# A change to a kernel

A Trainium2 kernel in raw Bass for eight cores. Each change is traced through the code before it is run; then its result is given, and at the end why.

## The inputs

From the reference program:

~~~python
kernel_name = 'mk_prb_d1_jaxref_1024_83de8c'
def setup_inputs(seed: int = 0):
    np.random.seed(seed)
    _w = jnp.asarray
    def _L0_attn_setup():
        import jax, jax.numpy as jnp
        import numpy as np
        DIM = 1024
        HEADS = 16
        HIDDEN = 2048
        EPS = 1e-06
        def _rmsnorm(x, scale):
            norm = jnp.linalg.norm(x, axis=-1, keepdims=True)
            return x * (scale * (x.shape[-1] ** 0.5 + EPS) / norm)
        key = jax.random.key(seed)
        ks = jax.random.split(key, 8)
        B, N, C = (4, 4096, DIM)
        s = 0.02
        return {'x': jax.random.normal(ks[0], (B, N, C), dtype=jnp.float32), 'scale1': jnp.ones((C,), jnp.float32), 'scale2': jnp.ones((C,), jnp.float32), 'gamma': jnp.ones((C,), jnp.float32), 'qkv_w': jax.random.normal(ks[1], (3 * C, C), jnp.float32) * s, 'proj_w': jax.random.normal(ks[2], (C, C), jnp.float32) * s, 'proj_b': jnp.zeros((C,), jnp.float32), 'conv1_w': jax.random.normal(ks[3], (HIDDEN, C), jnp.float32) * s, 'conv1_b': jnp.zeros((HIDDEN,), jnp.float32), 'conv2_w': jax.random.normal(ks[4], (C, HIDDEN), jnp.float32) * s, 'conv2_b': jnp.zeros((C,), jnp.float32)}
    _L0_attn_in = _L0_attn_setup()
    def _L0_ffn_setup():
        import jax, jax.numpy as jnp
        import numpy as np
        BLOCK = 16
        _GRID = jnp.array([0.0, 0.5, 1.0, 1.5, 2.0, 3.0, 4.0, 6.0], dtype=jnp.float32)
        _MID = jnp.array([0.25, 0.75, 1.25, 1.75, 2.5, 3.5, 5.0], dtype=jnp.float32)
        def fp4_quant_dequant(x):
            shape = x.shape
            xb = x.reshape(shape[:-1] + (shape[-1] // BLOCK, BLOCK))
            scale = jnp.max(jnp.abs(xb), axis=-1, keepdims=True) / 6.0
            scale = jnp.maximum(scale, jnp.float32(1e-12))
            xn = xb / scale
            idx = jnp.searchsorted(_MID, jnp.abs(xn))
            q = _GRID[idx] * jnp.sign(xn) * scale
            return q.reshape(shape)
        def fp4_linear(x, w):
            xq = fp4_quant_dequant(x)
            wq = fp4_quant_dequant(w)
            return jnp.einsum('bsk,nk->bsn', xq, wq)
        key = jax.random.key(seed)
        k1, k2, k3, k4 = jax.random.split(key, 4)
        H, I = (1024, 2816)
        x = jax.random.normal(k1, (4, 4096, H), dtype=jnp.float32)
        w_gate = jax.random.normal(k2, (I, H), dtype=jnp.float32) * 0.02
        w_up = jax.random.normal(k3, (I, H), dtype=jnp.float32) * 0.02
        w_down = jax.random.normal(k4, (H, I), dtype=jnp.float32) * 0.02
        return {'x': x, 'w_gate': w_gate, 'w_up': w_up, 'w_down': w_down}
    _L0_ffn_in = _L0_ffn_setup()
    _d = {
        "L0_attn_x": _L0_attn_in["x"],
        "L0_attn_scale1": _L0_attn_in["scale1"],
        "L0_attn_scale2": _L0_attn_in["scale2"],
        "L0_attn_gamma": _L0_attn_in["gamma"],
        "L0_attn_qkv_w": _L0_attn_in["qkv_w"],
        "L0_attn_proj_w": _L0_attn_in["proj_w"],
        "L0_attn_proj_b": _L0_attn_in["proj_b"],
        "L0_attn_conv1_w": _L0_attn_in["conv1_w"],
        "L0_attn_conv1_b": _L0_attn_in["conv1_b"],
        "L0_attn_conv2_w": _L0_attn_in["conv2_w"],
        "L0_attn_conv2_b": _L0_attn_in["conv2_b"],
        "L0_ffn_w_gate": _L0_ffn_in["w_gate"],
        "L0_ffn_w_up": _L0_ffn_in["w_up"],
        "L0_ffn_w_down": _L0_ffn_in["w_down"],
    }
    _x0 = _d["L0_attn_x"]
    _d["L0_attn_x"] = jax.random.normal(jax.random.fold_in(jax.random.key(seed), 1), (2, 8192, 1024), dtype=_x0.dtype)
    del _x0
    return _d
~~~

## The kernel

This version passes the check below. Parts that the changes do not touch are left out, as marked.

~~~python
import numpy as np
import ml_dtypes
from contextlib import ExitStack
import concourse.bass as bass
import concourse.mybir as mybir
from concourse.bass_utils import run_bass_kernel_spmd
F32 = mybir.dt.float32
BF16 = mybir.dt.bfloat16
AF = mybir.ActivationFunctionType
ALU = mybir.AluOpType
AX = mybir.AxisListType
BF = ml_dtypes.bfloat16
C = 1024
HID = 2048
IFF = 2816
NH = 16
QB = 16
SC6 = (1.0 + 2.0 ** -22) / 6.0
P22 = 2.0 ** 22
M22 = 1.5 * 2.0 ** 22
SB_LO = 16512
SB_HI = 229344
NSLOT = 4
SLOTB = 8704
OG0 = 12
class Waits:
    def __init__(self, engine):
        self.engine = engine
        self.seen = {}
    def wait_ge(self, sem, value):
        if self.seen.get(sem.num, 0) < value:
            self.engine.wait_ge(sem, value)
            self.seen[sem.num] = value
class Item:
    def __init__(self, kind, r, beat):
        self.kind = kind
        self.r = r
        self.beat = beat
def stat_beat(p):
    return p - 2 if p < 6 else 2 * p - 8
def rstd_beat(p):
    return stat_beat(p) + (0 if p < 6 else 1)
def norm_beat(n):
    p = n // 2
    return rstd_beat(p) + 1 + (n % 2 if p >= 6 else 0)
# ... lines 46 to 78 left out
    for b, (kind, a) in enumerate(beats):
# ... lines 80 to 116 left out
def build_nc(S_batch, S_core):
    nc = bass.Bass('TRN2', target_bir_lowering=False)
    NGO = S_core // 512
    T_own = S_core // 128
    T_all = S_batch // 128
    NW = IFF // 128
    def din(name, shape, dt=F32):
        return nc.dram_tensor(name, shape, dt, kind='ExternalInput').ap()
    def dtmp(name, shape, dt):
        return nc.dram_tensor(name, shape, dt, kind='Internal').ap()
# ... lines 127 to 142 left out
    d_y = nc.dram_tensor('y', [S_core, C], F32, kind='ExternalOutput').ap()
# ... lines 144 to 154 left out
    NB = len(beats)
    first_beat = {}
    for b, (kind, a) in enumerate(beats):
# ... lines 158 to 178 left out
        if it.kind not in 'hx':
# ... lines 180 to 184 left out
        if it.kind in 'gudxhp':
# ... lines 186 to 190 left out
        it.before = 16 * uses[it.slot]
# ... lines 192 to 197 left out
    for kind, a in beats:
# ... lines 199 to 202 left out
    hitem = {a: item_of['h', a] for a in unit_order}
    c1_order = [6, 7, 0, 1, 2, 3, 4, 5]
    fold_st = ([6, 7, 8, 9] * 2 + [0, 1, 2, 3, 4, 5, 6, 7]
               + [2, 3, 4, 5] * 2 + [4, 5] * 4)
    fold_before = [max([e for e in range(f) if fold_st[e] == fold_st[f]], default=None)
                   for f in range(32)]
    fold_use = [sum(fold_st[e] == fold_st[f] for e in range(f + 1)) for f in range(32)]
    fold_last = [max(f for f in range(32) if fold_st[f] == k) for k in range(10)]
    fold_loads, fold_ops = {}, {}
    b = first_beat['unit']
    for at_load, at_op, f0, f1 in [(b - 8, b - 4, 0, 4), (b - 4, b, 4, 8), (b, b + 1, 8, 12),
                                   (b, b + 2, 12, 16), (b + 2, b + 3, 16, 20)] + [
                                       (b + 3 + k, b + 4 + k, 20 + 2 * k, 22 + 2 * k)
                                       for k in range(6)]:
        fold_loads.setdefault(at_load, []).extend(range(f0, f1))
        fold_ops.setdefault(at_op, []).extend(range(f0, f1))
    es = ExitStack()
    def sem(name):
        return es.enter_context(nc.semaphore(name=name))
    def sems(name, n):
        return [sem(f'{name}{i}') for i in range(n)]
# ... lines 224 to 227 left out
    L_const = sems('l_const', 5)
# ... lines 229 to 238 left out
    L_cw = sems('l_cw', 10)
# ... lines 240 to 252 left out
    A_ksq = sem('a_ksq')
    A_kphi = sem('a_kphi')
    A_v = sem('a_v')
# ... lines 256 to 260 left out
    A_tr = sem('a_tr')
# ... lines 262 to 270 left out
    V_nmr = sem('v_nmr')
    V_own = sem('v_own')
    V_wk = sem('v_wk')
    V_wv = sem('v_wv')
    V_tr = sem('v_tr')
    V_c1 = sem('v_c1')
    V_max = sem('v_max')
    V_scl = sem('v_scl')
    V_inv = sem('v_inv')
    V_u = sem('v_u')
    V_t = sem('v_t')
    V_r = sem('v_r')
    V_kv = sem('v_kv')
# ... lines 284 to 296 left out
    P_k = sem('p_k')
    P_v = sem('p_v')
    P_q = sem('p_q')
# ... lines 300 to 302 left out
    P_pj = sem('p_pj')
# ... lines 304 to 308 left out
    B = [es.enter_context(nc.psum_tensor(f'ps{i}', [128, 512], F32)) for i in range(8)]
    def at(name, shape, dt, off):
        n = 4 if dt == F32 else 2
        for s in shape[1:]:
            n *= s
        assert SB_LO + off + n <= SB_HI, (name, SB_LO + off + n - SB_HI)
        return nc.alloc_sbuf_tensor_at(name, shape, dt, offset=SB_LO + off)
    cur = [0]
    def lin(name, shape, dt):
        n = 4 if dt == F32 else 2
        for s in shape[1:]:
            n *= s
        t = at(name, shape, dt, cur[0])
        cur[0] += (n + 31) // 32 * 32
        return t
    s1c = lin('s1sb', [128, 8], F32)
    s2c = lin('s2sb', [128, 8], F32)
# ... lines 326 to 344 left out
    KB = 1024
# ... lines 346 to 355 left out
        for kc in range(8):
# ... lines 357 to 377 left out
    RG = (112, 64)
    ring = [[[at(f'rg{s}_{m}_{kc}', [128, 512], BF16, A0 + (RG[s] + m * 8 + kc) * KB)
              for kc in range(8)] for m in range(2)] for s in range(2)]
    c1 = [at(f'c1_{kc}', [128, HID], BF16, A0 + (32 + 4 * kc) * KB) for kc in range(8)]
# ... lines 382 to 385 left out
    cst = [at(f'cst{i}', [128, C], F32, A0 + (136 + 4 * i if i < 6 else 40 + 4 * i) * KB)
           for i in range(10)]
# ... lines 388 to 395 left out
           for s in range(2)]
    yo = [at(f'yo{i}', [128, C], F32, SLOT0 + i * 4096) for i in range(4)]
    def blk(ap):
        return ap.rearrange("p (a b) -> p a b", b=QB)
    def width(occ):
        return 512 if occ < 5 else 256
    def kv_bank(t, k):
        return (0, 1, 2, 3, 7)[(4 * t + k) % 5]
    def q_bank(n):
        return (2, 3, 1, 0)[n % 4] if n < 8 else 6 + n % 2
    P_own = OG0 * 2
    stats_of = {}
    for p in range(2, T_all // 2):
        stats_of.setdefault(stat_beat(p), []).append(p)
# ... lines 410 to 415 left out
    def n_rstd(p):
        return p + 1 + max(0, p + 1 - P_own)
# ... lines 418 to 421 left out
    NQ = 8 * NGO
    def sync_program(engine):
        sp = Waits(engine)
        def x_load(n):
            if n >= 6:
                sp.wait_ge(A_norm, n - 5)
                if n - 6 >= T_all - T_own:
                    sp.wait_ge(A_xn, n - 5 - (T_all - T_own))
            engine.dma_start(xb[n % 6][:], d_x[n * 128:(n + 1) * 128, :]
                             ).then_inc(L_x[n % 6], 16)
        def xT_load(n):
            sp.wait_ge(A_norm, n + 1)
            if n >= 16:
                sp.wait_ge(P_v, 2 * (n - 16) + 2)
            elif n >= 8:
                sp.wait_ge(V_wv, 8)
            else:
                sp.wait_ge(G_row, 2)
                sp.wait_ge(P_tr, 4)
            engine.dma_start(xT[(n // 4) % 4][:, :, (n % 4) * 128:(n % 4 + 1) * 128],
                             xn1[n % 4][:], transpose=True).then_inc(L_xn[n % 4], 16)
        def xo_load(t):
            if t >= 4:
                sp.wait_ge(L_oa[t % 4], 16 * (t // 4))
            else:
                sp.wait_ge(P_v, 2 * T_all)
            engine.dma_start(xo[t % 4][:],
                             d_x[OG0 * 512 + t * 128:OG0 * 512 + (t + 1) * 128, :]
                             ).then_inc(L_xo[t % 4], 16)
        def ring_load(occ, kcs):
            s, w = occ % 2, width(occ)
            for r in range(occ * 4, occ * 4 + w // 128):
                for k in 'gu':
                    it = item_of[k, r]
                    sp.wait_ge(L_st[it.slot], it.store)
            if occ == 0:
                sp.wait_ge(A_norm, T_all)
            elif occ == 1:
                sp.wait_ge(V_c1, 16)
            else:
                sp.wait_ge(P_up, pair0[occ - 1, 0])
            for kc in kcs:
                for m, dq in enumerate((d_wgq, d_wuq)):
                    engine.dma_start(ring[s][m][kc][:, 0:w],
                                     dq[occ * 512:occ * 512 + w, kc * 128:(kc + 1) * 128],
                                     transpose=True).then_inc(L_rg[s], 16)
        def xqT_load(kc):
            for t in range(T_own):
                it = item_of['x', t]
                sp.wait_ge(L_st[it.slot], it.store)
            sp.wait_ge(P_kv, T_all)
            for it in user[NSLOT:]:
                sp.wait_ge(L_st[it.slot], it.store)
            engine.dma_start(xqT[kc][:], d_xq[:, kc * 128:(kc + 1) * 128],
                             transpose=True).then_inc(L_xq, 16)
        def x2T_load(g):
            sp.wait_ge(L_xn2[0], 16 * (2 * g + 2))
            sp.wait_ge(L_xn2[1], 16 * (2 * g + 2))
            if g:
                sp.wait_ge(P_c1, 16 * g)
            else:
                sp.wait_ge(P_pj, 2 * 4)
            for kc in range(8):
                engine.dma_start(x2T[kc][:],
                                 d_xn2[g * 512:(g + 1) * 512, kc * 128:(kc + 1) * 128],
                                 transpose=True).then_inc(L_x2T, 16)
        def wd_load(n0, n1):
            for n in range(n0, n1):
                hh, kc = n // 22, n % 22
                for r in range(11 * hh, 11 * hh + 11):
                    it = item_of['d', r]
                    sp.wait_ge(L_st[it.slot], it.store)
                engine.dma_start(wd[kc][hh][:],
                                 d_wdqT[hh * 512:(hh + 1) * 512, kc * 128:(kc + 1) * 128],
                                 transpose=True).then_inc(L_wd, 16)
        def hqT_load(g, k0, k1):
            for kc in range(k0, k1):
                occ = kc // 4
                us = [2 * g, 2 * g + 1] if occ < 5 else [g]
                for u in us:
                    sp.wait_ge(L_st[hitem[occ, u].slot], hitem[occ, u].store)
                if g >= 2:
                    sp.wait_ge(P_dn, 2 * (4 * (g - 2) + 4))
                engine.dma_start(hqT[g % 2][kc][:],
                                 d_hq[g * 512:(g + 1) * 512, kc * 128:(kc + 1) * 128],
                                 transpose=True).then_inc(L_hT[g % 2], 16)
        def cw_load(f):
            k = fold_st[f]
            if fold_before[f] is not None:
                e = fold_before[f]
                if e < 16:
                    sp.wait_ge(V_c1, e + 1)
                else:
                    sp.wait_ge(G_c2, e - 15)
            if k >= 6:
                sp.wait_ge(P_q, NQ)
            elif k == 0:
                sp.wait_ge(A_q, NQ)
            elif k == 1:
                sp.wait_ge(V_oz, NQ)
            elif k == 2:
                sp.wait_ge(L_xn2[0], 16 * (T_own // 2))
                sp.wait_ge(L_xn2[1], 16 * (T_own // 2))
            else:
                sp.wait_ge(V_xn2, T_own)
                sp.wait_ge(G_xo, T_own)
            if f < 16:
                kc = c1_order[f // 2]
                src = d_c1T[kc * 128:(kc + 1) * 128, (f % 2) * C:(f % 2 + 1) * C]
            else:
                src = d_c2T[(f - 16) * 128:(f - 15) * 128, :]
            engine.dma_start(cst[k][:], src).then_inc(L_cw[k], 16)
        x_load(0)
        x_load(1)
        for kc in (0, 2, 4, 6):
            engine.dma_start(stA[kc][:], d_qkvT[kc * 128:(kc + 1) * 128, C:2 * C]
                             ).then_inc(L_k[kc], 16)
        x_load(2)
        x_load(3)
        sp.wait_ge(L_v[5], 16)
        for n in range(4, 10):
            x_load(n)
        for b, (kind, a) in enumerate(beats):
            for f in fold_loads.get(b, []):
                cw_load(f)
            if kind == 'kv':
                for n in norms_of.get(b, []):
                    xT_load(n)
                    if n + 6 < T_all:
                        x_load(n + 6)
            elif kind == 'fin':
                for r in range(8):
                    it = item_of['p', r]
                    sp.wait_ge(L_st[it.slot], it.store)
                sp.wait_ge(P_k, 2 * T_all)
                for kc in range(8):
                    engine.dma_start(pj[kc][:], d_pjf[kc * 128:(kc + 1) * 128, :]
# ... lines 559 to 564 left out
                if 4 <= a + 2 < T_own:
                    xo_load(a + 2)
                if a < 4:
                    ring_load(0, (2 * a, 2 * a + 1))
                if a == 6:
                    x2T_load(0)
            elif kind == 'unit':
                occ, u = a
                if occ == 0 and u >= 2:
                    ring_load(1, range(2 * u - 4, min(2 * u - 2, 8)))
                if u == 0 and 1 <= occ <= 4:
                    ring_load(occ + 1, range(8))
                elif a == (5, 0):
                    sp.wait_ge(P_up, pair0[5, 0])
                    wd_load(0, 16)
                elif occ == 5:
                    sp.wait_ge(P_up, pair0[a])
                    hqT_load(0, 8 * u - 8, min(8 * u, 20))
                    if u == 3:
                        wd_load(16, 20)
            elif kind == 'conv2':
                if a % 4 == 0 and a // 4 + 1 < NGO:
                    x2T_load(a // 4 + 1)
            elif kind == 'drain' and a == 0:
                sp.wait_ge(P_up, n_pairs)
                wd_load(20, 44)
                sp.wait_ge(P_c1, 16 * NGO)
                hqT_load(0, 20, 22)
                hqT_load(1, 0, 22)
            elif kind == 'down':
# ... lines 595 to 599 left out
    def scalar_program(engine):
        ac = Waits(engine)
        def fold0(kc):
            ac.wait_ge(L_k[kc], 16)
            ac.wait_ge(L_const[0], 16)
            engine.activation(wq_[1, kc][:], stA[kc][:], AF.Copy, scale=s1c[:, kc:kc + 1]
                              ).then_inc(A_fold0, 1)
# ... lines 607 to 622 left out
        def norm(n):
            ac.wait_ge(V_nmr, n // 2 + 1)
            ac.wait_ge(A_rstd, n_rstd(n // 2))
            ac.wait_ge(L_x[n % 6], 16 * (n // 6 + 1))
            if n >= 8:
                ac.wait_ge(L_xn[n % 4], 16 * (n // 4 - 1))
            elif n >= 4:
                ac.wait_ge(P_tr, n - 3)
            engine.activation(xn1[n % 4][:], xb[n % 6][:], AF.Identity, bias=nall[:, n % 16:n % 16 + 1],
                              scale=rall[:, n:n + 1]).then_inc(A_norm, 1)
        def own_norm(r):
            n, it = T_all - T_own + r, item_of['x', r]
            prev = it.prev
            if prev.kind == 'w':
                ac.wait_ge(A_fold, prev.fold)
            else:
                ac.wait_ge(G_out, prev.pool)
            ac.wait_ge(V_own, r // 2 + 1)
            ac.wait_ge(A_rstd, n_rstd(n // 2))
            engine.activation(val[it.slot][:], xb[n % 6][:], AF.Identity,
                              bias=own_n[:, r:r + 1], scale=own_r[:, r:r + 1]
                              ).then_inc(A_xn, 1)
        def turned(n):
            ac.wait_ge(P_tr, n + 1)
            engine.copy(xT[0][:, 0:4, n * 128:(n + 1) * 128],
                        B[4 + 2 * (n % 2)][:].rearrange("p (k c) -> p k c", c=128)
                        ).then_inc(A_tr, 1)
        def x_norm(t):
            ac.wait_ge(L_xo[t % 4], 16 * (t // 4 + 1))
            ac.wait_ge(V_own, T_own // 2)
            ac.wait_ge(V_xn2, t - 2)
            ac.wait_ge(G_xo, t - 2)
            engine.activation(x1[t % 3][:], xo[t % 4][:], AF.Identity, bias=own_n[:, t:t + 1],
                              scale=own_r[:, t:t + 1]).then_inc(A_n, 1)
        def k_square(t, hh):
            ac.wait_ge(P_k, 2 * t + hh + 1)
            if t >= 2:
                ac.wait_ge(A_kphi, t - 1)
            engine.activation(ksq[t % 2][:, hh * 512:(hh + 1) * 512], B[kv_bank(t, hh)][:], AF.Square
                              ).then_inc(A_ksq, 1)
        def k_phi(t):
            ac.wait_ge(A_ksq, 2 * t + 2)
            if t >= 3:
                ac.wait_ge(P_kv, t - 2)
            engine.activation(kphi[t % 3][:], ksq[t % 2][:], AF.Exp, scale=-0.5
                              ).then_inc(A_kphi, 1)
        def v_copy(t, hh):
            ac.wait_ge(P_v, 2 * t + hh + 1)
            ac.wait_ge(G_init, 6 if t < 2 else 7)
            if t >= 3:
                ac.wait_ge(P_kv, t - 2)
            engine.copy(vext[t % 3][:].rearrange("p (h e) -> p h e", e=65)
                        [:, hh * 8:hh * 8 + 8, 0:64],
                        B[kv_bank(t, 2 + hh)][:].rearrange("p (h e) -> p h e", e=64)).then_inc(A_v, 1)
        def q_phi(g, j):
            n = g * 8 + j
            ac.wait_ge(P_q, n + 1)
            if n >= 2:
                ac.wait_ge(A_q, n - 1)
# ... lines 682 to 689 left out
        def item_g(it):
            sl = it.slot
            if it.quant:
                ac.wait_ge(V_u, it.q)
                if it.before:
                    ac.wait_ge(L_st[sl], it.before)
                engine.activation(mag[sl][:], val[sl][:], AF.Abs, scale=P22
                                  ).then_inc(A_abs, 1)
            elif it.kind == 'w':
                ac.wait_ge(L_job[sl], it.load)
                ac.wait_ge(V_wv, 8)
                engine.activation(wq_[0, it.r][:], val[sl][:], AF.Copy,
                                  scale=s1c[:, it.r:it.r + 1]).then_inc(A_fold, 1)
        def recip_den(g, j):
            n = g * 8 + j
            z = zz[n % 2]
            ac.wait_ge(P_den, n + 1)
            if n >= 2:
                ac.wait_ge(V_oz, n - 1)
            else:
                ac.wait_ge(L_xn[2 + n], 16 * (T_all // 4 - 1))
            engine.activation(z[:], B[2 * (n % 2) + 1][:], AF.Ln, bias=eps6[:]
                              ).then_inc(A_den, 1)
            ac.wait_ge(A_den, n + 1)
            engine.activation(z[:], z[:], AF.Exp, scale=-1.0).then_inc(A_z, 1)
        def row_rms(t):
            ac.wait_ge(V_x1, 2 * t + 2)
# ... lines 717 to 728 left out
        def xn2_store(t):
            ac.wait_ge(V_xn2, t + 1)
            engine.dma_start(d_xn2[t * 128:(t + 1) * 128, :], xn2[t % 2][:]
                             ).then_inc(L_xn2[t % 2], 16)
        def y_load(t):
            if t >= 4:
                ac.wait_ge(L_y[t % 4], 16 * (t // 4))
            else:
                for it in user[:NSLOT]:
                    ac.wait_ge(L_st[it.slot], it.store)
            ac.wait_ge(L_ob[t % 2], 16 * (t // 2 + 1))
            engine.dma_start(yo[t % 4][:], d_oa[t * 128:(t + 1) * 128, :]
                             ).then_inc(L_yo[t % 4], 16)
# ... lines 742 to 744 left out
        for kc in (1, 3, 5, 7):
# ... lines 746 to 751 left out
        for n in range(2):
            turned(n)
        for kc in (1, 3, 5, 7):
            fold0(kc)
        rstd(1)
        for n in range(2, 4):
            norm(n)
        for b, (kind, a) in enumerate(beats):
            if kind == 'kv':
                t = a
                k_square(t, 0)
                k_square(t, 1)
                k_phi(t)
                if t == 0:
                    turned(2)
                    turned(3)
                ns = norms_of.get(b, [])
                v_copy(t, 0)
                for n in ns[:1]:
                    norm(n)
                v_copy(t, 1)
                for n in ns[1:]:
                    norm(n)
                for p in rstds_of.get(b, []):
                    rstd(p)
                for n in ns:
# ... lines 778 to 819 left out
            elif kind == 'conv1':
                g, q = a
                for m in range(4 * q, 4 * q + 4):
# ... lines 823 to 826 left out
                    else:
                        ac.wait_ge(V_oz, NQ)
                        ac.wait_ge(L_xn2[0], 16 * (T_own // 2))
                        ac.wait_ge(L_xn2[1], 16 * (T_own // 2))
                        ac.wait_ge(G_xo, T_own)
                        e = fold_last[m // 4]
                        if e < 16:
                            ac.wait_ge(V_c1, e + 1)
                        else:
                            ac.wait_ge(G_c2, e - 15)
                    ac.wait_ge(L_const[2], 16)
                    engine.activation(hdT[m][:], B[6 + m % 2][:], AF.Gelu,
                                      bias=c1bc[:, m:m + 1]).then_inc(A_gelu, 1)
            elif kind == 'drain' and a == 1:
                y_load(0)
                y_load(1)
            elif kind == 'down':
                if a + 2 < T_own:
                    y_load(a + 2)
                ac.wait_ge(V_y, 2 * a + 2)
                engine.dma_start(d_y[a * 128:(a + 1) * 128, :], yo[a % 4][:]
                                 ).then_inc(L_y[a % 4], 16)
            if b:
                for it in by_beat[b - 1]:
                    item_g(it)
    def vector_program(engine):
        ve = Waits(engine)
        def stats(p):
            bn = bnb[p % 2]
# ... lines 856 to 862 left out
            for i in range(2):
                n = 2 * p + i
                engine.bn_aggr(mv[:, 2 * n:2 * n + 2], bn[:, i * 12:(i + 1) * 12]
                               ).then_inc(V_ag, 1)
        def turned(n):
            ve.wait_ge(P_tr, n + 1)
            engine.tensor_copy(xT[0][:, 4:8, n * 128:(n + 1) * 128],
                               B[5 + 2 * (n % 2)][:].rearrange("p (k c) -> p k c", c=128)
                               ).then_inc(V_tr, 1)
        def shift(p):
            mean = mv[:, 4 * p:4 * p + 4].rearrange("p (i k) -> p i k", k=2)[:, :, 0]
            ve.wait_ge(A_rstd, n_rstd(p))
            engine.scalar_tensor_tensor(nall[:, 2 * p % 16:2 * p % 16 + 2], mean, -1.0,
                                        rall[:, 2 * p:2 * p + 2], ALU.mult, ALU.mult
                                        ).then_inc(V_nmr, 1)
            if p >= P_own:
                c0 = 2 * (p - P_own)
                engine.scalar_tensor_tensor(own_n[:, c0:c0 + 2], mean, -1.0,
                                            own_r[:, c0:c0 + 2], ALU.mult, ALU.mult
                                            ).then_inc(V_own, 1)
# ... lines 883 to 901 left out
        def round_blocks(it):
            sl = it.slot
            ve.wait_ge(A_abs, it.q)
            engine.scalar_tensor_tensor(val[sl][:], mag[sl][:], M22, val[sl][:],
                                        ALU.max, ALU.add).then_inc(V_t, 1)
            ve.wait_ge(V_t, it.q)
            engine.scalar_tensor_tensor(val[sl][:], mag[sl][:], M22, val[sl][:],
                                        ALU.max, ALU.subtract, reverse1=True
                                        ).then_inc(V_r, 1)
        def normalise_num(g, j):
            n = g * 8 + j
            ve.wait_ge(P_num, n + 1)
            ve.wait_ge(A_z, n + 1)
            engine.tensor_tensor(phb[g][j][:], B[2 * (n % 2)][:], zz[n % 2][:], ALU.mult
                                 ).then_inc(V_oz, 1)
        def add_x1(t):
            for hh in range(2):
                cs = slice(hh * 512, (hh + 1) * 512)
                ve.wait_ge(P_pj, 2 * t + hh + 1)
                if t < T_own // 2:
                    ve.wait_ge(G_n, t + 1)
                else:
                    ve.wait_ge(A_n, t + 1 - T_own // 2)
                engine.tensor_tensor(x1[t % 3][:, cs], B[4 + hh][:], x1[t % 3][:, cs], ALU.add
                                     ).then_inc(V_x1, 1)
        def c1_fold(f):
            kc = c1_order[f // 2]
            if kc >= 6:
                ve.wait_ge(P_q, NQ)
            else:
                ve.wait_ge(P_pj, 2 * (8 + 4 * (kc // 2)))
            ve.wait_ge(L_cw[fold_st[f]], 16 * fold_use[f])
            ve.wait_ge(L_const[1], 16)
            engine.tensor_scalar(c1[kc][:, (f % 2) * C:(f % 2 + 1) * C], cst[fold_st[f]][:],
                                 s2c[:, kc:kc + 1], None, ALU.mult).then_inc(V_c1, 1)
        def scale_xn2(t):
            ve.wait_ge(A_r2, t + 1)
            engine.tensor_scalar(xn2[t % 2][:], x1[t % 3][:], ssq[:, t:t + 1], None, ALU.mult
                                 ).then_inc(V_xn2, 1)
        def jobs(b):
            old = [it for it in by_round[b] if it.quant]
            for it in by_beat[b]:
                if it.quant:
                    scale_blocks(it)
                    if old:
                        round_blocks(old.pop(0))
            for it in old:
                round_blocks(it)
# ... lines 950 to 953 left out
        for kc in (0, 2, 4, 6):
            ve.wait_ge(L_k[kc], 16)
            ve.wait_ge(L_const[0], 16)
            engine.tensor_scalar(wq_[1, kc][:], stA[kc][:], s1c[:, kc:kc + 1], None, ALU.mult
                                 ).then_inc(V_wk, 1)
        stats(1)
        shift(1)
        for kc in range(8):
            ve.wait_ge(L_v[kc], 16)
            engine.tensor_scalar(wq_[2, kc][:], stB[kc][:], s1c[:, kc:kc + 1], None, ALU.mult
                                 ).then_inc(V_wv, 1)
            if kc == 2:
                turned(2)
                turned(3)
        for b, (kind, a) in enumerate(beats):
# ... lines 969 to 1019 left out
                    cs = slice(hh * 512, (hh + 1) * 512)
                    ve.wait_ge(P_dn, 2 * a + hh + 1)
                    ve.wait_ge(L_yo[a % 4], 16 * (a // 4 + 1))
                    engine.tensor_tensor(yo[a % 4][:, cs], B[2 * (a % 4) + hh][:],
                                         yo[a % 4][:, cs], ALU.add).then_inc(V_y, 1)
            for f in fold_ops.get(b, []):
                if f < 16:
                    c1_fold(f)
            jobs(b)
            if kind == 'kv':
                for p in rstds_of.get(b, []):
                    shift(p)
    def gpsimd_program(engine):
        gp = Waits(engine)
        def src_of(it):
            rows = slice(it.r * 128, (it.r + 1) * 128) if it.kind != 'h' else None
            if it.kind == 'w':
                return d_qkvT[rows, 0:C]
            if it.kind == 'p':
                return d_projT[rows, :]
            if it.kind == 'g':
                return d_wg[rows, :]
            if it.kind == 'u':
                return d_wu[rows, :]
            return d_wd[rows, :]
        def dst_of(it):
            if it.kind == 'h':
                occ, u = it.r
                w = width(occ)
                nt = C // w
                return d_hq[u * nt * 128:(u + 1) * nt * 128, occ * 512:occ * 512 + w
                            ].rearrange("(i p) c -> p i c", p=128)
            rows = slice(it.r * 128, (it.r + 1) * 128)
            return {'p': d_pjf, 'g': d_wgq, 'u': d_wuq, 'd': d_wdq, 'x': d_xq
                    }[it.kind][rows, :]
        def load(it):
            engine.dma_start(val[it.slot][:], src_of(it)).then_inc(L_job[it.slot], 16)
        def finish_item(it):
# ... lines 1058 to 1064 left out
            elif it.kind == 'p':
                gp.wait_ge(L_job[sl], it.load)
                gp.wait_ge(L_const[4], 16)
                if it.before:
                    gp.wait_ge(L_st[sl], it.before)
# ... lines 1070 to 1081 left out
        def x_norm(t):
            gp.wait_ge(L_xo[t % 4], 16 * (t // 4 + 1))
            gp.wait_ge(V_own, T_own // 2)
            if t >= 3:
                gp.wait_ge(V_xn2, t - 2)
                gp.wait_ge(G_xo, t - 2)
            else:
                gp.wait_ge(A_kphi, T_all)
                gp.wait_ge(P_kv, T_all)
            engine.tensor_scalar(x1[t % 3][:], xo[t % 4][:], own_r[:, t:t + 1],
                                 own_n[:, t:t + 1], ALU.mult, ALU.add).then_inc(G_n, 1)
        def x_sum(t):
            gp.wait_ge(V_x1, 2 * t + 2)
            if t < T_own // 2:
                gp.wait_ge(G_n, t + 1)
            else:
                gp.wait_ge(A_n, t + 1 - T_own // 2)
            engine.tensor_tensor(xo[t % 4][:], x1[t % 3][:], xo[t % 4][:], ALU.add
                                 ).then_inc(G_xo, 1)
            gp.wait_ge(G_xo, t + 1)
            engine.dma_start(d_oa[t * 128:(t + 1) * 128, :], xo[t % 4][:]
                             ).then_inc(L_oa[t % 4], 16)
        def c2_fold(f):
            gp.wait_ge(P_pj, 2 * T_own)
            for k in range(4):
                gp.wait_ge(L_oa[k], 16 * (T_own // 4))
            gp.wait_ge(L_cw[fold_st[f]], 16 * fold_use[f])
            engine.tensor_tensor(c2[f - 16][:], cst[fold_st[f]][:], gam[:], ALU.mult
                                 ).then_inc(G_c2, 1)
        def oat_load(t):
            gp.wait_ge(L_oa[t % 4], 16 * (t // 4 + 1))
            if t >= 2:
                gp.wait_ge(L_ob[t % 2], 16 * (t // 2))
            else:
                gp.wait_ge(G_xo, T_own)
                gp.wait_ge(V_xn2, T_own)
                gp.wait_ge(V_c1, 16)
                gp.wait_ge(G_c2, 16)
            engine.dma_start(oat[t % 2][:], d_oa[t * 128:(t + 1) * 128, :]
                             ).then_inc(L_oat[t % 2], 16)
        def oat_store(t):
            gp.wait_ge(V_oa, 2 * t + 2)
            engine.dma_start(d_oa[t * 128:(t + 1) * 128, :], oat[t % 2][:]
                             ).then_inc(L_ob[t % 2], 16)
        engine.memset(eps6[:], 1e-6).then_inc(G_init, 1)
        engine.memset(eps5[:], 1e-5).then_inc(G_init, 1)
        engine.dma_start(s1c[:], d_s1c[:]).then_inc(L_const[0], 16)
        engine.memset(kvbd[:], 0.0).then_inc(G_init, 1)
        engine.memset(ksbd[:], 0.0).then_inc(G_init, 1)
# ... lines 1131 to 1133 left out
        for kc in range(8):
            engine.dma_start(stB[kc][:], d_qkvT[kc * 128:(kc + 1) * 128, 2 * C:3 * C]
                             ).then_inc(L_v[kc], 16)
        engine.dma_start(s2c[:], d_s2c[:]).then_inc(L_const[1], 16)
        engine.dma_start(c1bc[:], d_c1bc[:]).then_inc(L_const[2], 16)
        engine.dma_start(ones1[:], d_ones1[:]).then_inc(L_const[3], 16)
        gp.wait_ge(L_v[5], 16)
        gp.wait_ge(V_wk, 4)
        gp.wait_ge(A_fold0, 4)
        engine.memset(vext[2][:], 1.0).then_inc(G_init, 1)
        for it in items[:NSLOT + 2]:
            load(it)
        engine.dma_start(gam[:], d_gamma.partition_broadcast(128)).then_inc(L_const[4], 16)
        for n, (d_b, dst) in enumerate(((d_pb, gpb), (d_c2b, gc2b))):
            if n:
                gp.wait_ge(G_row, n)
            engine.dma_start(rowt[:], d_b[:]).then_inc(L_row, 16)
            gp.wait_ge(L_row, 16 * (n + 1))
            gp.wait_ge(L_const[4], 16)
            engine.tensor_tensor(dst[:], rowt[:], gam[0:1, :], ALU.mult).then_inc(G_row, 1)
        for b, (kind, a) in enumerate(beats):
# ... lines 1155 to 1177 left out
    def tensor_program(engine):
        pe = Waits(engine)
        def project(bank, t, part, hh, done):
            xt, i = xT[(t // 4) % 4], t % 4
            for kc in range(8):
                mm = engine.matmul(bank[:], xt[:, kc, i * 128:(i + 1) * 128],
                                   wq_[part, kc][:, hh * 512:(hh + 1) * 512],
                                   start=kc == 0, stop=kc == 7)
            mm.then_inc(done, 1)
        def turn(n):
            pe.wait_ge(L_id, 16)
            pe.wait_ge(A_norm, n + 1)
            if n >= 2:
                pe.wait_ge(A_tr, n - 1)
                pe.wait_ge(V_tr, n - 1)
            for kc in range(8):
                mm = engine.matmul(B[4 + 2 * (n % 2) + kc // 4]
                                   [:, kc % 4 * 128:(kc % 4 + 1) * 128],
                                   xn1[n][:, kc * 128:(kc + 1) * 128], ident[:],
                                   start=kc % 4 == 0, stop=kc % 4 == 3)
            mm.then_inc(P_tr, 1)
        def query(g, j):
            n = g * 8 + j
            if n == 0:
                pe.wait_ge(A_fold, 8)
            if n < 2:
                pe.wait_ge(A_ksq, 2 * T_all - 1 + n)
            elif n < 4:
                pe.wait_ge(A_v, 2 * T_all - 6 + 2 * n)
            elif n in (8, 9):
                pe.wait_ge(V_kv, 12)
            elif n < 8:
                pe.wait_ge(A_qsq, n - 3)
            else:
                pe.wait_ge(A_qsq, n - 1)
            for kc in range(8):
                mm = engine.matmul(B[q_bank(n)][:], wq_[0, kc][:, j * 128:(j + 1) * 128],
                                   xT[g][:, kc, :], start=kc == 0, stop=kc == 7)
            mm.then_inc(P_q, 1)
        def kv(t):
            pe.wait_ge(A_kphi, t + 1)
            pe.wait_ge(A_v, 2 * t + 2)
            kp, ve = kphi[t % 3], vext[t % 3]
            for j in range(8):
                bank, sl = B[4 + j // 3], j % 3
                mm = engine.matmul(bank[:, sl * 130:(sl + 1) * 130],
                                   kp[:, j * 128:(j + 1) * 128], ve[:, j * 130:(j + 1) * 130],
                                   start=t == 0 and sl == 0,
                                   stop=t == T_all - 1 and j in (2, 5, 7))
            mm.then_inc(P_kv, 1)
# ... lines 1228 to 1241 left out
        def proj_half(t, hh):
            g, i = t // 4, t % 4
            pe.wait_ge(L_pj, 128)
            pe.wait_ge(L_const[3], 16)
            pe.wait_ge(G_row, 2)
            pe.wait_ge(V_oz, g * 8 + 8)
# ... lines 1248 to 1254 left out
            engine.matmul(B[4 + hh][:], ones1[:], gpb[:, hh * 512:(hh + 1) * 512],
                          start=False, stop=True).then_inc(P_pj, 1)
        turn(0)
        turn(1)
        for b, (kind, a) in enumerate(beats):
            if kind == 'kv':
                t = a
                if t < 4:
                    pe.wait_ge(A_tr, t + 1)
                    pe.wait_ge(V_tr, t + 1)
                else:
                    pe.wait_ge(L_xn[t % 4], 16 * (t // 4))
                if t == 0:
                    pe.wait_ge(V_wk, 4)
                    pe.wait_ge(A_fold0, 4)
                if t >= 2:
                    pe.wait_ge(A_v, 2 * (t - 2) + 2)
                project(B[kv_bank(t, 0)], t, 1, 0, P_k)
                if t:
                    pe.wait_ge(A_ksq, 2 * (t - 1) + 1)
                project(B[kv_bank(t, 1)], t, 1, 1, P_k)
                if t >= 2:
                    kv(t - 2)
                if t:
                    pe.wait_ge(A_ksq, 2 * (t - 1) + 2)
                else:
                    turn(2)
                    turn(3)
                    pe.wait_ge(A_tr, 4)
                    pe.wait_ge(V_tr, 4)
                    pe.wait_ge(V_wv, 8)
                project(B[kv_bank(t, 2)], t, 2, 0, P_v)
                if t:
                    pe.wait_ge(A_v, 2 * (t - 1) + 1)
                project(B[kv_bank(t, 3)], t, 2, 1, P_v)
            elif kind == 'fin':
                query(0, 0)
                kv(T_all - 2)
                query(0, 1)
                query(0, 2)
                kv(T_all - 1)
                for j in range(3, 8):
                    query(0, j)
# ... lines 1298 to 1309 left out
            elif kind == 'unit':
# ... lines 1311 to 1315 left out
                for k in range(nt):
# ... lines 1317 to 1322 left out
                    elif p < 2:
                        pe.wait_ge(A_den, NQ)
                        pe.wait_ge(V_oz, NQ)
                    else:
                        pe.wait_ge(V_x1, 2 * T_own)
# ... lines 1328 to 1330 left out
                                               xqT[kc][:, t * 128:(t + 1) * 128],
                                               ring[occ % 2][m][kc][:, 0:w],
                                               start=kc == 0, stop=kc == 7)
                        mm.then_inc(done, 1)
            elif kind == 'conv1':
                g, q = a
                pe.wait_ge(V_c1, 16)
                pe.wait_ge(L_x2T, 128 * (g + 1))
                for m in range(4 * q, 4 * q + 4):
                    n = 16 * g + m
                    if m >= 2:
                        pe.wait_ge(A_gelu, n - 1)
                    elif g:
                        pe.wait_ge(V_oa, 2 * (4 * g - 1) + m + 1)
                    else:
                        pe.wait_ge(A_qsq, NQ)
                    for kc in range(8):
                        mm = engine.matmul(B[6 + m % 2][:], c1[kc][:, m * 128:(m + 1) * 128],
# ... lines 1349 to 1388 left out
_NC_CACHE = {}
def _get_nc(S_batch, S_core):
    key = (S_batch, S_core)
    if key not in _NC_CACHE:
        _NC_CACHE[key] = build_nc(S_batch, S_core)
    return _NC_CACHE[key]
def kernel(L0_attn_x, L0_attn_scale1, L0_attn_scale2, L0_attn_gamma,
# ... lines 1396 to 1399 left out
    B, S, _ = x.shape
# ... lines 1401 to 1437 left out
~~~

## The check

Each version is built for the chip and then run in the instruction-level simulator with its race detector on. The run must end, and the outputs must be finite and agree with the reference within bounds. A version can fail by a data race, a semaphore race, a deadlock, NaN or inf, wrong values, a read of memory that it has not written, or a refusal by the build. The simulator fills memory that was never written with NaN and refuses most reads of bytes that still belong to an earlier tile.

## Change 1, to the kernel above

~~~diff
--- before.py
+++ after.py
@@ -210,7 +210,7 @@
     fold_last = [max(f for f in range(32) if fold_st[f] == k) for k in range(10)]
     fold_loads, fold_ops = {}, {}
     b = first_beat['unit']
-    for at_load, at_op, f0, f1 in [(b - 8, b - 4, 0, 4), (b - 4, b, 4, 8), (b, b + 1, 8, 12),
+    for at_load, at_op, f0, f1 in [(b - 8, b - 4, 0, 4), (b - 3, b, 4, 8), (b, b + 1, 8, 12),
                                    (b, b + 2, 12, 16), (b + 2, b + 3, 16, 20)] + [
                                        (b + 3 + k, b + 4 + k, 20 + 2 * k, 22 + 2 * k)
                                        for k in range(6)]:
@@ -274,6 +274,7 @@
     V_wv = sem('v_wv')
     V_tr = sem('v_tr')
     V_c1 = sem('v_c1')
+    A_c1 = sem('a_c1')
     V_max = sem('v_max')
     V_scl = sem('v_scl')
     V_inv = sem('v_inv')
@@ -399,8 +400,12 @@
         return ap.rearrange("p (a b) -> p a b", b=QB)
     def width(occ):
         return 512 if occ < 5 else 256
+    halves = [(t, k) for t in range(3) for k in (0, 1)]
+    halves += [(t, k) for t in range(3) for k in (2, 3)]
+    halves += [(t, k) for t in range(3, T_all) for k in range(4)]
+    half_at = {h: i for i, h in enumerate(halves)}
     def kv_bank(t, k):
-        return (0, 1, 2, 3, 7)[(4 * t + k) % 5]
+        return (0, 1, 2, 3, 7)[half_at[t, k] % 5]
     def q_bank(n):
         return (2, 3, 1, 0)[n % 4] if n < 8 else 6 + n % 2
     P_own = OG0 * 2
@@ -457,7 +462,7 @@
             if occ == 0:
                 sp.wait_ge(A_norm, T_all)
             elif occ == 1:
-                sp.wait_ge(V_c1, 16)
+                sp.wait_ge(A_c1, 12)
             else:
                 sp.wait_ge(P_up, pair0[occ - 1, 0])
             for kc in kcs:
@@ -509,8 +514,10 @@
             k = fold_st[f]
             if fold_before[f] is not None:
                 e = fold_before[f]
-                if e < 16:
+                if e < 4:
                     sp.wait_ge(V_c1, e + 1)
+                elif e < 16:
+                    sp.wait_ge(A_c1, e - 3)
                 else:
                     sp.wait_ge(G_c2, e - 15)
             if k >= 6:
@@ -542,8 +549,9 @@
         for n in range(4, 10):
             x_load(n)
         for b, (kind, a) in enumerate(beats):
-            for f in fold_loads.get(b, []):
-                cw_load(f)
+            if kind == 'unit':
+                for f in fold_loads.get(b, []):
+                    cw_load(f)
             if kind == 'kv':
                 for n in norms_of.get(b, []):
                     xT_load(n)
@@ -568,6 +576,8 @@
                     ring_load(0, (2 * a, 2 * a + 1))
                 if a == 6:
                     x2T_load(0)
+                for f in fold_loads.get(b, []):
+                    cw_load(f)
             elif kind == 'unit':
                 occ, u = a
                 if occ == 0 and u >= 2:
@@ -583,8 +593,13 @@
                     if u == 3:
                         wd_load(16, 20)
             elif kind == 'conv2':
+                for f in fold_loads.get(b, []):
+                    cw_load(f)
                 if a % 4 == 0 and a // 4 + 1 < NGO:
                     x2T_load(a // 4 + 1)
+            elif kind == 'conv1':
+                for f in fold_loads.get(b, []):
+                    cw_load(f)
             elif kind == 'drain' and a == 0:
                 sp.wait_ge(P_up, n_pairs)
                 wd_load(20, 44)
@@ -654,6 +669,13 @@
             ac.wait_ge(G_xo, t - 2)
             engine.activation(x1[t % 3][:], xo[t % 4][:], AF.Identity, bias=own_n[:, t:t + 1],
                               scale=own_r[:, t:t + 1]).then_inc(A_n, 1)
+        def c1_fold(f):
+            kc = c1_order[f // 2]
+            ac.wait_ge(P_pj, 2 * T_own)
+            ac.wait_ge(L_cw[fold_st[f]], 16 * fold_use[f])
+            ac.wait_ge(L_const[1], 16)
+            engine.activation(c1[kc][:, (f % 2) * C:(f % 2 + 1) * C], cst[fold_st[f]][:],
+                              AF.Copy, scale=s2c[:, kc:kc + 1]).then_inc(A_c1, 1)
         def k_square(t, hh):
             ac.wait_ge(P_k, 2 * t + hh + 1)
             if t >= 2:
@@ -759,12 +781,20 @@
         for b, (kind, a) in enumerate(beats):
             if kind == 'kv':
                 t = a
-                k_square(t, 0)
-                k_square(t, 1)
-                k_phi(t)
                 if t == 0:
+                    k_square(0, 0)
+                    k_square(0, 1)
                     turned(2)
                     turned(3)
+                    k_phi(0)
+                    for k in (1, 2):
+                        k_square(k, 0)
+                        k_square(k, 1)
+                        k_phi(k)
+                elif t >= 3:
+                    k_square(t, 0)
+                    k_square(t, 1)
+                    k_phi(t)
                 ns = norms_of.get(b, [])
                 v_copy(t, 0)
                 for n in ns[:1]:
@@ -831,7 +861,7 @@
                         ac.wait_ge(G_xo, T_own)
                         e = fold_last[m // 4]
                         if e < 16:
-                            ac.wait_ge(V_c1, e + 1)
+                            ac.wait_ge(A_c1, e - 3)
                         else:
                             ac.wait_ge(G_c2, e - 15)
                     ac.wait_ge(L_const[2], 16)
@@ -846,6 +876,9 @@
                 ac.wait_ge(V_y, 2 * a + 2)
                 engine.dma_start(d_y[a * 128:(a + 1) * 128, :], yo[a % 4][:]
                                  ).then_inc(L_y[a % 4], 16)
+            for f in fold_ops.get(b, []):
+                if 4 <= f < 16:
+                    c1_fold(f)
             if b:
                 for it in by_beat[b - 1]:
                     item_g(it)
@@ -926,10 +959,7 @@
                                      ).then_inc(V_x1, 1)
         def c1_fold(f):
             kc = c1_order[f // 2]
-            if kc >= 6:
-                ve.wait_ge(P_q, NQ)
-            else:
-                ve.wait_ge(P_pj, 2 * (8 + 4 * (kc // 2)))
+            ve.wait_ge(P_q, NQ)
             ve.wait_ge(L_cw[fold_st[f]], 16 * fold_use[f])
             ve.wait_ge(L_const[1], 16)
             engine.tensor_scalar(c1[kc][:, (f % 2) * C:(f % 2 + 1) * C], cst[fold_st[f]][:],
@@ -1023,7 +1053,7 @@
                     engine.tensor_tensor(yo[a % 4][:, cs], B[2 * (a % 4) + hh][:],
                                          yo[a % 4][:, cs], ALU.add).then_inc(V_y, 1)
             for f in fold_ops.get(b, []):
-                if f < 16:
+                if f < 4:
                     c1_fold(f)
             jobs(b)
             if kind == 'kv':
@@ -1115,7 +1145,7 @@
             else:
                 gp.wait_ge(G_xo, T_own)
                 gp.wait_ge(V_xn2, T_own)
-                gp.wait_ge(V_c1, 16)
+                gp.wait_ge(A_c1, 12)
                 gp.wait_ge(G_c2, 16)
             engine.dma_start(oat[t % 2][:], d_oa[t * 128:(t + 1) * 128, :]
                              ).then_inc(L_oat[t % 2], 16)
@@ -1184,6 +1214,22 @@
                                    wq_[part, kc][:, hh * 512:(hh + 1) * 512],
                                    start=kc == 0, stop=kc == 7)
             mm.then_inc(done, 1)
+        def free_bank(t, k):
+            at = half_at[t, k]
+            if at >= 5:
+                t0, k0 = halves[at - 5]
+                if k0 < 2:
+                    pe.wait_ge(A_ksq, 2 * t0 + k0 + 1)
+                else:
+                    pe.wait_ge(A_v, 2 * t0 + k0 - 1)
+        def keys(t):
+            for hh in range(2):
+                free_bank(t, hh)
+                project(B[kv_bank(t, hh)], t, 1, hh, P_k)
+        def values(t):
+            for hh in range(2):
+                free_bank(t, 2 + hh)
+                project(B[kv_bank(t, 2 + hh)], t, 2, hh, P_v)
         def turn(n):
             pe.wait_ge(L_id, 16)
             pe.wait_ge(A_norm, n + 1)
@@ -1267,26 +1313,21 @@
                 if t == 0:
                     pe.wait_ge(V_wk, 4)
                     pe.wait_ge(A_fold0, 4)
-                if t >= 2:
-                    pe.wait_ge(A_v, 2 * (t - 2) + 2)
-                project(B[kv_bank(t, 0)], t, 1, 0, P_k)
-                if t:
-                    pe.wait_ge(A_ksq, 2 * (t - 1) + 1)
-                project(B[kv_bank(t, 1)], t, 1, 1, P_k)
-                if t >= 2:
-                    kv(t - 2)
-                if t:
-                    pe.wait_ge(A_ksq, 2 * (t - 1) + 2)
-                else:
-                    turn(2)
-                    turn(3)
+                    keys(0)
+                    for n in (2, 3):
+                        turn(n)
+                    keys(1)
+                    pe.wait_ge(A_tr, 3)
+                    pe.wait_ge(V_tr, 3)
+                    keys(2)
                     pe.wait_ge(A_tr, 4)
                     pe.wait_ge(V_tr, 4)
                     pe.wait_ge(V_wv, 8)
-                project(B[kv_bank(t, 2)], t, 2, 0, P_v)
-                if t:
-                    pe.wait_ge(A_v, 2 * (t - 1) + 1)
-                project(B[kv_bank(t, 3)], t, 2, 1, P_v)
+                elif t >= 3:
+                    keys(t)
+                if t >= 2:
+                    kv(t - 2)
+                values(t)
             elif kind == 'fin':
                 query(0, 0)
                 kv(T_all - 2)
@@ -1334,7 +1375,8 @@
                         mm.then_inc(done, 1)
             elif kind == 'conv1':
                 g, q = a
-                pe.wait_ge(V_c1, 16)
+                pe.wait_ge(V_c1, 4)
+                pe.wait_ge(A_c1, 12)
                 pe.wait_ge(L_x2T, 128 * (g + 1))
                 for m in range(4 * q, 4 * q + 4):
                     n = 16 * g + m
~~~

### Trace

**1. The diff, hunk by hunk.**
- Fold schedule: the loads of folds 4 to 7 move from beat `b - 4` to `b - 3`.
- New semaphore `A_c1`.
- `halves` and `half_at` renumber the key and value halves over PSUM banks 0, 1, 2, 3, 7.
- `ring_load(1)`, `cw_load`, the conv1 gelu, `oat_load` and the conv1 matmuls wait on `A_c1` in place of most `V_c1` counts.
- `cw_load` calls move to per-kind places in the sync program.
- A ScalarE `c1_fold` is added for f in 4..15; the VectorE one keeps f < 4 and waits only on `P_q`.
- ScalarE at kv beat 0 takes the squares and phis for t = 0, 1, 2, with `turned(2)` and `turned(3)` between.
- TensorE gains `free_bank`, `keys` and `values`; beat 0 issues keys 0, turns 2 and 3, keys 1, keys 2, then values 0. The old bank waits go.

**2. Bank numbers.** Indices 0 to 5 are (0,0), (0,1), (1,0), (1,1), (2,0), (2,1), on banks 0, 1, 2, 3, 7, 0. Indices 6 to 11 are (0,2), (0,3), (1,2), (1,3), (2,2), (2,3), on banks 1, 2, 3, 7, 0, 1. For t >= 3 the index is 12 + 4(t-3) + k = 4t + k, so the old banks return and the ending, where `query` takes over banks, has the same bank numbers.

**3. Are the `free_bank` counts right?** Index 5 reuses (0,0): `A_ksq` >= 1. Index 6 reuses (0,1): 2. Index 7 reuses (1,0): 3. Index 9 reuses (2,0): 5. Index 10 reuses (2,1): 6. Index 11 reuses (0,2): `A_v` >= 0 + 2 - 1 = 1. Index 12 reuses (0,3): 2. Index 16 reuses (2,3): 6. Index 17 reuses (3,0): `A_ksq` >= 7. ScalarE increments `A_ksq` and `A_v` in increasing (t, half) order, so each count names the intended reader. For t = T_all - 1, half 0 has index 4t and reuses index 4t - 5, which is (t-2, 3): `A_v` >= 2(t-2) + 2, the removed wait exactly. This covers reuse among the halves only; indices 0 to 4 get no wait at all.

**4. Who else uses the first five banks?** `turn(n)` writes `B[4 + 2 * (n % 2) + kc // 4]`. For n = 2 that is banks 4 and 5, for n = 3 banks 6 and 7. ScalarE's `turned` reads `B[4 + 2 * (n % 2)]`, so bank 6 for n = 3. VectorE's `turned` reads `B[5 + 2 * (n % 2)]`, so bank 7 for n = 3. Bank 7 is also that of index 4, (2,0), the first half of `keys(2)`. Is the VectorE read of bank 7 finished before `keys(2)` writes it?

**5. Beat 0 on TensorE.** In issue order:
- `keys(0)` on banks 0 and 1.
- `turn(2)`: waits `A_tr` >= 1 and `V_tr` >= 1.
- `turn(3)`: waits `A_tr` >= 2 and `V_tr` >= 2, writes banks 6 and 7, raises `P_tr` to 4.
- `keys(1)` on banks 2 and 3, no bank wait.
- `pe.wait_ge(A_tr, 3)` and `pe.wait_ge(V_tr, 3)`.
- `keys(2)`: `free_bank(2, 0)` has at = 4, so `if at >= 5` skips it; `project(B[7], 2, 1, 0, P_k)` starts with `start=kc == 0`.
- Only afterwards `pe.wait_ge(A_tr, 4)` and `pe.wait_ge(V_tr, 4)`.

VectorE increments `V_tr` once per `turned`, in the order 0, 1, 2, 3. The count 3 therefore means that `turned(2)` is done. `turned(3)`, which reads bank 7, gives the count 4.

**6. Could another edge order them?** `V_tr` >= 3 says nothing of the following VectorE instruction. `A_tr` >= 3 concerns ScalarE and bank 4. `keys(1)` adds TensorE time but no wait on VectorE. `V_wv` >= 8, which follows `turned(3)` in VectorE's program, is awaited after `keys(2)`. The weight waits `V_wk` and `A_fold0` precede the turns. The `A_ksq` wait at index 5 comes after bank 7's matmuls. So no printed wait lies between VectorE's read `B[5 + 2 * (n % 2)]` at n = 3 and the matmuls into bank 7. The Trainium skill's PSUM page says that a TensorE write and a VectorE read on one bank and quadrant at the same time collide; both accesses here span all 128 partitions.

**7. Does the former code differ here?** It does: `A_tr` and `V_tr` >= 4 came before the first value half, and at t = 0 only banks 0 to 3 were used. Bank 7 was first reached at t = 1, after those waits. The new issue order, with `keys(1)` and `keys(2)` in beat 0, moves bank 7 ahead of the wait of 4. The read-after-write need of `keys(2)`, column block 2 of `xT[0]`, is met by the count 3; the write-after-read need of bank 7 is not. Finding: an unordered read and write of bank 7.

**8. Deadlock at beat 0?** ScalarE needs `P_k` 1 and 2, then `P_tr` 3 and 4, then `P_k` 3 to 6, then `P_v` 1. TensorE raises them in that order, and its own waits (`A_tr`, `V_tr` and `A_ksq` 1 among them) are met earlier on the other engines. `norm(2)` and `norm(3)` are issued before the loop and feed the turns. `k_square(2)` waits `A_kphi` >= 1, which `k_phi(0)` has given. The cycle does not close, so execution does reach `keys(2)`.

**9. Other kv buffers.** `ksq[t % 2]` at t = 2 is guarded by `A_kphi` >= 1. `kphi` for t = 0, 1, 2 uses three distinct slots, and t = 3 waits `P_kv` >= 1. `kv(0)` starts bank 4 at beat 2, after the wait for `A_tr` 4 and `V_tr` 4. `xT_load(16)` waits `P_v` >= 2, and key 0 runs ahead of value 0 on TensorE, so both readers are covered.

**10. ScalarE folds.** AF.Copy with a `[128,1]` scale from SBUF is the form of `fold0`; the operands are fp32 in and bf16 out, both in SBUF. f = 4 gives `A_c1` 1 and f = 15 gives 12, so `e - 3` fits. Load 14 takes stage 6 after fold 4 and waits `A_c1` >= 1. Gelu writers into stages 0 and 1 wait for folds 8 and 9, that is 5 and 6. `P_pj` >= `2 * T_own` lies above each removed projection count that the fold needs.

**11. Moved loads.** Loads 8 to 15 still precede their folds; `ring_load(1)` first runs at unit (0,2), beat `b + 2`, where folds 12 to 15 are issued on ScalarE from loads queued at beat `b`. The beat list comes from make_plan, which is left out, so whether beat `b - 3` is of the kind that now calls `cw_load` cannot be read here; this carries no weight.

**12. Weighing.** The bank 7 conflict is met in the first kv beat, before any moved fold, and on every schedule the two accesses lack an order. A detector that goes by waits should report it even where `keys(1)` takes long enough for the values to survive. The late fold changes look sound. A failure is expected as a data race on PSUM bank 7 between VectorE's `turned(3)` and TensorE's `keys(2)`.

Verdict before the run: it fails with a data race (chance of passing: 4 in 100).

### Result

The version failed with a data race.

~~~text
PsumBankConflict: PSUM bank conflict (core 0): PE WRITE(ps7) and the earlier DVE READ(ps7) both use PSUM bank 7, partitions 0-31, and nothing orders them: the earlier instruction is DVE instruction #25 and engine PE is only synchronized with DVE instructions through #24.
Prior Instruction I-3739 : DVE TensorCopy out=[dt.bfloat16@xT0_102_set+2432:[[4096, 128], [512, 4], [1, 128]]] in=[dt.float32@ps7_set:[[512, 128], [1, 512]]]  update:S[v_tr]++1
Current Instruction I-7233 :  PE Matmult out=[dt.float32@ps7_set:[[512, 128], [1, 512]]] in=[dt.bfloat16@w1_0_114_set:[[1024, 128], [1, 512]], dt.bfloat16@xT0_102_set+256:[[4096, 128], [1, 128]]] start_tensor_calc=True stop_tensor_calc=False tile_size=(128, 128) tile_position=(0, 0) 
~~~

## Trying a fix

Steps 5 and 6 found this fault. DVE instruction #25 is `turned(3)`, reading `ps7`; `pe.wait_ge(V_tr, 3)` covers only `turned(2)`, hence "through #24". The PE write is the first matmul of `keys(2)`. A repair can make PE wait for `V_tr` 4 before it.

~~~diff
--- before.py
+++ after.py
@@ -1319,5 +1319,5 @@
                     keys(1)
                     pe.wait_ge(A_tr, 3)
-                    pe.wait_ge(V_tr, 3)
+                    pe.wait_ge(V_tr, 4)
                     keys(2)
                     pe.wait_ge(A_tr, 4)
~~~

With the count at 4, `turned(3)` ends its read of bank 7 before `keys(2)` writes there. `turned(3)` needs only `P_tr` 4, raised by `turn(3)` before this wait, so no cycle forms. `A_tr` may stay at 3, since ScalarE's `turned(3)` reads bank 6, and the wait for 4 still precedes `values(0)`. What remains is a fault in the moved loads or folds that the early stop hid, where some beat code is left out. Chance of passing: 87 in 100.

The patched version passed the check.

The run confirms that `pe.wait_ge(V_tr, 4)` cures the conflict and that no second fault lay behind it in the simulator; it was not run on a chip. No order is added beyond need, since the bank 7 read must end before `keys(2)`. Given up is the overlap of `keys(2)` with VectorE's `turned(3)`. The moved loads and folds passed only together with the rest.

## Why change 1 failed

The rule that decides the case: a wait on a semaphore count raised by one engine's compute instructions orders that engine's compute instructions up to the one that gives it, and two engines' accesses to one PSUM bank and quadrant need an order, whether they are for reuse among the halves or not.

In the kernel before change 1 the first use of bank 7 by a half was index 4 at t = 1, after `pe.wait_ge(V_tr, 4)`.

A run on the chip could be harmed: the PSUM page says a TensorE write overlapping a VectorE read in one bank and quadrant raises `PSUM_COLLISION`, and that the colliding read mostly gets wrong data. Overlap depends on timing.

The trace in hindsight. The forecast was right, by the cause reported. Step 5 decided it.

Step 10 is false in "lies above each removed projection count": with 8192 rows, `T_all` is 64 and `OG0` leaves `T_own` 16, so `2 * T_own` is 32, and the removed count for `kc` 4 and 5 is 2 × (8 + 8) = 32, equal. The fold is still covered.

Step 1 is false in "waits only on `P_q`": the VectorE fold also waits on `L_cw` and `L_const[1]`.

Step 7's "only banks 0 to 3 were used" and "first reached at t = 1" hold of the halves alone: `turn(1)` before the loop and `turn(3)` at t = 0 also write bank 7.

Step 11 leaned on the left-out beat and unit order. The patched version keeps the moved loads and folds and passes, so those doubts settle for the simulator.

To carry over. When PSUM banks are renumbered or work is moved ahead of a wait, list every other engine's last read or write of each bank before its new first use, including indices the reuse helper skips, and check that a wait's count includes that access.
